# A change to a kernel

A Trainium2 kernel in raw Bass for eight cores. Each change is traced through the code before it is run; then its result is given, and at the end why.

## The inputs

From the reference program:

~~~python
kernel_name = 'mk_prb_d1_jaxref_4096_1995b4'
~~~

The reference program's inputs, by name, type and shape, before any split over the cores:

~~~text
L0_attn_x: float32 [1, 8192, 4096]
L0_attn_Wq: float32 [4096, 4096]
L0_attn_bq: float32 [4096]
L0_attn_Wk: float32 [4096, 4096]
L0_attn_bk: float32 [4096]
L0_attn_Wv: float32 [4096, 4096]
L0_attn_bv: float32 [4096]
L0_attn_bias_weight: float32 [16, 3]
L0_ffn_weight: float32 [4096, 4096]
~~~

## The kernel

This version passes the check below. Parts that the changes do not touch are left out, as marked.

~~~python
import contextlib
import math
import numpy as np
import ml_dtypes
import concourse.bass as bass
import concourse.mybir as mybir
F32 = mybir.dt.float32
BF16 = mybir.dt.bfloat16
A = mybir.AluOpType
AX = mybir.AxisListType.X
ACT = mybir.ActivationFunctionType
BF = ml_dtypes.bfloat16
L = 8192
DM = 4096
FS = 512
HD = 256
NM = 16
KCH = 32
NG = 8
NS = 16
MCN = 64
EPS = 1e-5
MAGIC = 12582912.0
KB = 1024
LA = 2
WSLOT = 12
# ... lines 27 to 48 left out
def host_constants():
    C, rev, met = _build_tables()
    biv = C[:, :, [4, 5, 6]]
    scale = 1.0 / math.sqrt(HD)
    bivf = np.ascontiguousarray(biv.transpose(2, 0, 1).reshape(3, 64)).astype(np.float32)
    rconst = np.tile(np.repeat(rev, 8)[None, :], (2, 1)).astype(np.float32)
    dconst = np.tile((scale * np.diag(rev * met)).reshape(1, 64), (2, 1)).astype(np.float32)
    return dict(bivf=bivf, rconst=rconst, dconst=dconst)
# ... lines 57 to 63 stand in the diff
    d_wv = nc.dram_tensor("wv", [NG, 128, 4, FS], F32, kind="ExternalInput").ap()
    d_wf = nc.dram_tensor("wf", [DM, DM], F32, kind="ExternalInput").ap()
# ... lines 66 to 73 left out
    d_out = nc.dram_tensor("out", [L, FS], F32, kind="ExternalOutput").ap()
    d_kscr = nc.dram_tensor("k_scr", [FS, L], BF16, kind="Internal").ap()
# ... lines 76 to 82 stand in the diff
    def at(name, shape, dtype, off):
        end = off + int(np.prod(shape[1:])) * mybir.dt.size(dtype)
        assert end <= ARENA_PP, (name, end)
        return nc.alloc_sbuf_tensor_at(name, shape, dtype, offset=base + off)
    RA, RB, RC, RD, RE, RF = (0, 32 * KB, 64 * KB + 256, 96 * KB + 256, 128 * KB + 256, 160 * KB + 256)
    RG = RF + 32 * KB
    wkT = at("wkT", [128, KCH, FS], BF16, RA)
# ... lines 90 to 93 left out
    wiT = at("wiT", [128, KCH, FS], BF16, RC)
    xn = [at(f"xn{i}", [128, KCH, 512], BF16, (RD, RE)[i]) for i in range(2)]
# ... lines 96 to 102 stand in the diff
    expS = [at(f"expS{i}", [128, 512], BF16, RF + 24 * KB + KB * i) for i in range(4)]
# ... lines 104 to 110 stand in the diff
        off = _pk[0]
        t = at(n, s, d, off)
        _pk[0] = off + ((int(np.prod(s[1:])) * mybir.dt.size(d) + 31) // 32) * 32
        return t
# ... lines 115 to 123 left out
    tmpr = sb("tmpr", [128, 4], F32)
    assert _pk[0] <= RG + 12 * KB
    _pk[0] = RG + 12 * KB
    stat = sb("stat", [128, NM, 4, 4], F32)
    sx_all = sb("sx_all", [128, 64], F32)
    rmul = sb("rmul", [128, 64], F32)
# ... lines 130 to 135 left out
    c_eps = sb("c_eps", [128, 1], F32)
    nmx = sb("nmx", [128, 4, NM], F32)
    nqk = sb("nqk", [128, 2], F32)
    nsr = sb("nsr", [128, 2], F32)
    eb = sb("eb", [128, 1], F32)
# ... lines 141 to 146 stand in the diff
    c_rc = at("c_rc", [2, 64], F32, RE + 16 * KB + 256)
    c_dc = at("c_dc", [2, 64], F32, RE + 16 * KB + 512)
# ... lines 149 to 152 left out
    pb = [es.enter_context(nc.psum_tensor(f"pb{i}", [128, 512], F32)) for i in range(8)]
    s_bank = (6, 4, 5)
    def sem(name):
        return es.enter_context(nc.semaphore(name))
    s_cst, s_abf, s_amm, s_tdma, s_ini = sem("CST"), sem("ABF"), sem("AMM"), sem("TDMA"), sem("INI")
# ... lines 158 to 169 stand in the diff
    s_sq, s_sqs, s_nm, s_nr = sem("SQUARE"), sem("SQSUM"), sem("NORMMM"), sem("NORMRED")
    s_nq, s_nsq, s_eb = sem("NORMMAX"), sem("NORMSQRT"), sem("EXPBIAS")
    s_kc = [sem(f"KCHUNK{i}") for i in range(8)]
    s_vc = [sem(f"VCHUNK{i}") for i in range(8)]
    s_one = sem("VONES")
    s_q2 = [sem(f"Q2LD{i}") for i in range(2)]
# ... lines 176 to 228 stand in the diff
        for k in range(3 if s < 2 else 6):
            if nwf < 64:
                per.insert(2 * k + 1, ("wf", 0, nwf))
                nwf += 1
# ... lines 233 to 267 stand in the diff
                            "(a p) t -> p a t", p=128)).then_inc(s_kc[c], 16)
        def v_chunk(h, c):
            e.dma_start(out=V_res[:, 8 * c:8 * c + 8, 0:HD],
                        in_=d_vscr[c * 1024:(c + 1) * 1024, h * HD:(h + 1) * HD].rearrange(
                            "(a p) f -> p a f", p=128)).then_inc(s_vc[c], 16)
        def q_load(s):
# ... lines 274 to 281 stand in the diff
        for c in range(7):
# ... lines 283 to 287 left out
        e.wait_ge(s_pg, 12 * 15 + 8)
        for c in range(7):
            v_chunk(0, c)
# ... lines 291 to 296 stand in the diff
            q_load(s + 1)
# ... lines 298 to 305 stand in the diff
                        if s >= 1:
                            e.wait_ge(s_yst[lc], 16 * s)
# ... lines 308 to 313 stand in the diff
            k_chunk(1, c)
            e.wait_ge(*pv_done(i))
            v_chunk(1, c)
        def y_load(lt, lc):
# ... lines 318 to 320 left out
            e.wait_ge(s_yst[lc], 16 * (lt + 1))
            e.dma_start(out=yt[lc][:, 0:HD], in_=d_y0[r:r + 128, :]).then_inc(s_yl[lc], 16)
            e.dma_start(out=yt[lc][:, HD:FS], in_=d_xsl[r:r + 128, HD:FS]).then_inc(s_yl[lc], 16)
# ... lines 324 to 332 stand in the diff
            if s + 1 < 2 * NS:
# ... lines 334 to 342 stand in the diff
        nv = [0]
        def then_self(inst):
            nv[0] += 1
            inst.then_inc(s_vself, 1)
        def wait_self():
            e.wait_ge(s_vself, nv[0])
# ... lines 349 to 353 left out
        then_self(e.tensor_mul(out=c_A[:], in0=pb[7][0:2, 0:64], in1=c_rc[:]))
        wait_self()
        then_self(e.tensor_add(out=c_A[:], in0=c_A[:], in1=c_dc[:]))
        then_self(e.tensor_copy(out=bqTb[:], in_=bqT[:]))
        wait_self()
        e.tensor_copy(out=c_Abf[:], in_=c_A[:]).then_inc(s_abf, 1)
# ... lines 360 to 421 stand in the diff
                e.wait_ge(s_nm, 4 * m + j - 1)
            e.tensor_tensor(out=sqs[j % 2][:], in0=sq[0][:], in1=sq[1][:], op=A.add).then_inc(s_sqs, 1)
# ... lines 424 to 439 stand in the diff
            e.tensor_copy(out=wqb[g % 2][:], in_=chunks(ring[pos["wq", 0, g] % 4], 512)).then_inc(s_wqc, 1)
# ... lines 441 to 475 stand in the diff
        then_self(e.reduce_max(out=nqk[:, 0:1], in_=nmx[:, 0:2, :].rearrange("p a b -> p (a b)"), axis=AX))
        e.reduce_max(out=nqk[:, 1:2], in_=nmx[:, 2:4, :].rearrange("p a b -> p (a b)"), axis=AX).then_inc(s_nq, 1)
        e.wait_ge(s_nsq, 1)
        then_self(e.tensor_mul(out=eb[:], in0=nsr[:, 0:1], in1=nsr[:, 1:2]))
# ... lines 480 to 482 left out
        def normalise(s):
# ... lines 484 to 487 left out
            for lc in range(4):
# ... lines 489 to 492 left out
                e.scalar_tensor_tensor(out=dst, in0=accs[:, lc, 0:HD], scalar=rec[:, lc:lc + 1], in1=dst,
                                       op0=A.mult, op1=A.add).then_inc(s_nrm, 1)
        def stats2_end(s):
            wait_self()
# ... lines 497 to 503 stand in the diff
            then_self(e.tensor_sub(out=tmpa[:], in0=hi, in1=mean))
# ... lines 505 to 510 left out
            then_self(e.tensor_scalar(out=sx_all[:, cols], in0=tmpa[:], scalar1=1.0 / 127.0, scalar2=1e-8,
                                      op0=A.mult, op1=A.max))
# ... lines 513 to 521 stand in the diff
            then_self(e.tensor_scalar_mul(out=s_wcol[:], in0=pb[7][:, 0:1], scalar1=1.0 / (DM * DM)))
# ... lines 523 to 527 left out
        def wi_group(t, g):
# ... lines 529 to 531 left out
            then_self(e.tensor_scalar(out=t, in0=t, scalar1=-1.0, scalar2=MAGIC, op0=A.max, op1=A.add))
# ... lines 533 to 555 stand in the diff
            for k, t in enumerate(tiles2[s]):
                n = pos2[t]
                src = ring[n % 3][:]
# ... lines 559 to 561 left out
                elif t[0] == "wf":
                    e.tensor_reduce(out=wfp[:, t[2]:t[2] + 1], in_=src, axis=AX, op=A.add,
                                    apply_absolute_value=True).then_inc(s_t2, 1)
# ... lines 565 to 585 stand in the diff
            e.wait_ge(s_yb, n + 1)
            e.scalar_tensor_tensor(out=yt[lc][:], in0=pb[7][:], scalar=sx_all[:, n:n + 1], in1=yt[lc][:],
                                   op0=A.mult, op1=A.add).then_inc(s_y, 1)
        for lt in range(NS):
# ... lines 590 to 596 left out
    def scalar_prog(e):
        for dst, src in ((c_bwT, d_bwT), (c_bivf, d_bivf), (c_rc, d_rc), (c_dc, d_dc), (bkT, d_bk), (bqT, d_bq)):
            e.dma_start(out=dst[:], in_=src).then_inc(s_cst, 16)
        e.wait_ge(s_abf, 1)
        e.wait_ge(s_ini, 1)
        for hh in range(2):
# ... lines 603 to 613 stand in the diff
            e.wait_ge(s_pg, n + 1)
            if n >= 4:
                e.wait_ge(s_ob[sl], 16 * (n // 4))
            src = pb[n % 6][:]
            if r < 8:
                b = (bkT if r < 4 else bqe)[:, r % 4:r % 4 + 1]
                e.activation(out=ob[sl][:], in_=src, func=ACT.Identity, bias=b).then_inc(s_ev, 1)
# ... lines 621 to 623 left out
                e.activation(out=sq[r % 2][:], in_=src, func=ACT.Square, bias=b).then_inc(s_sq, 1)
            else:
                e.copy(out=ob[sl][:], in_=src).then_inc(s_ev, 1)
# ... lines 627 to 629 left out
                dst = scr[(r % 4) * 128:(r % 4 + 1) * 128, m * 512:(m + 1) * 512]
# ... lines 631 to 653 stand in the diff
        e.wait_ge(s_bqm, 1)
        e.copy(out=bqe[:], in_=pb[7][:, 0:4]).then_inc(s_bqe, 1)
        for r in range(4):
            evict(0, r)
        for g in range(8):
            for kk in range(4):
                k = 4 * g + kk
                e.wait_ge(s_fold, k + 1)
                e.copy(out=wqT[:, k, :], in_=pb[6 + k % 2][:]).then_inc(s_fev, 1)
# ... lines 663 to 694 stand in the diff
                e.wait_ge(s_ac, 4 * s + lc + 1)
# ... lines 696 to 699 left out
                e.copy(out=accs[:, lc, :], in_=pb[lc][:, 0:HD + 1]).then_inc(s_ae, 1)
        for i in range(2 * NS * MCN):
# ... lines 702 to 705 left out
            e.activation(out=expS[i % 4][:], in_=pb[s_bank[i % 3]][:], func=ACT.Exp, bias=eb[:]).then_inc(s_ex, 1)
# ... lines 707 to 709 left out
    def tensor_prog(e):
# ... lines 711 to 714 left out
        for j in range(4):
            inst = e.matmul(pb[7][:, j:j + 1], c_T[:, (j // 2) * 128:(j // 2 + 1) * 128], bqTb[:, j:j + 1],
                            start=True, stop=True)
        inst.then_inc(s_bqm, 1)
        def bank_free(n):
            if n >= 6:
                e.wait_ge(s_ev, n - 5)
                k = n - 6
                m, r = divmod(k, 12)
                if r < 8:
                    e.wait_ge(s_sq, 8 * m + r + 1)
        def proj_group(m, r, w, k):
            n = 12 * m + r
            c = r % 4
            cols = slice(c * 128, (c + 1) * 128)
# ... lines 730 to 735 left out
        def streamed(m, r0, w, ready):
            for r in range(r0, r0 + 4):
                bank_free(12 * m + r)
            for g in range(8):
                ready(g)
                for k in range(4 * g, 4 * g + 4):
                    for r in range(r0, r0 + 4):
                        inst = proj_group(m, r, w, k)
                        if k == KCH - 1:
                            inst.then_inc(s_pg, 1)
        def by_group(m, r, w):
            bank_free(12 * m + r)
            for k in range(KCH):
                inst = proj_group(m, r, w, k)
            inst.then_inc(s_pg, 1)
        def norm_mm(m, j):
# ... lines 752 to 755 left out
            e.matmul(pb[6 + j % 2][:], ones_b[:], sqs[j % 2][:], start=True, stop=True).then_inc(s_nm, 1)
        def fold(g):
            e.wait_ge(s_wqc, g + 1)
            for kk in range(4):
# ... lines 760 to 764 left out
                for oc in range(4):
                    inst = e.matmul(pb[6 + k % 2][:, oc * 128:(oc + 1) * 128],
                                    wqb[g % 2][:, oc, kk * 128:(kk + 1) * 128],
# ... lines 768 to 788 stand in the diff
            e.wait_ge(s_fev, 4 * (g + 1))
        def v_ready0(g):
# ... lines 791 to 797 stand in the diff
                norm_mm(0, 0)
                norm_mm(0, 1)
                streamed(0, 8, wvT, v_ready0)
# ... lines 801 to 807 stand in the diff
                        norm_mm(m, r - 4)
                    if r in (8, 10):
                        norm_mm(m, r // 2 - 2)
        def qk(i):
# ... lines 812 to 814 left out
            if s in (0, NS) and mc % 8 == 0:
                e.wait_ge(s_kc[mc // 8], 16 * (s // NS + 1))
            if i == 0:
                e.wait_ge(s_nr, 4 * NM)
            if i == 1:
                e.wait_ge(s_ev, 12 * NM)
            if i >= 3:
                e.wait_ge(s_ex, i - 2)
            for d in range(2):
                inst = e.matmul(pb[s_bank[i % 3]][:], K_res[:, d, mc * 128:(mc + 1) * 128], q2[s % 2][:, d, :],
                                start=(d == 0), stop=(d == 1))
            inst.then_inc(s_sr, 1)
        def pv(i):
# ... lines 828 to 831 left out
            if s in (0, NS) and mc % 8 == 0:
                e.wait_ge(s_vc[mc // 8], 16 * (s // NS + 1))
            for lc in range(4):
                if mc == 0 and s:
                    e.wait_ge(s_ae, 4 * (s - 1) + lc + 1)
                inst = e.matmul(pb[lc][:, 0:HD + 1], expS[i % 4][:, lc * 128:(lc + 1) * 128], V_res[:, mc, 0:HD + 1],
                                start=(mc == 0), stop=(mc == MCN - 1))
                if mc == MCN - 1:
                    inst.then_inc(s_ac, 1)
            if mc < MCN - 1:
# ... lines 842 to 851 stand in the diff
                inst = e.matmul(pb[7][:], xi[lt % 2][:, k, lc * 128:(lc + 1) * 128], wiT[:, k, :],
                                start=(k == 0), stop=(k == KCH - 1))
            inst.then_inc(s_ff, 1)
# ... lines 855 to 857 left out
        for i in range(NI):
            s, mc = divmod(i, MCN)
            if i == WSLOT * MCN:
                e.wait_ge(s_wfs, 1)
                e.matmul(pb[7][:, 0:1], ones_f[:], wft[:], start=True, stop=True).then_inc(s_wfm, 1)
            if s >= NS and mc % 16 == 0:
                ffn(s - NS, mc // 16)
            if i + LA < NI:
# ... lines 866 to 881 stand in the diff
        e.dma_start(out=bv_bc[:], in_=d_bv[0:1, :].partition_broadcast(128)).then_inc(s_bvl, 16)
        e.wait_ge(s_bvl, 16)
        def y0_store(s):
            for lc in range(4):
# ... lines 886 to 914 stand in the diff
            e.wait_ge(s_nrm, 64 + n + 1)
            e.dma_start(out=d_out[r:r + 128, :], in_=yt[lc][:]).then_inc(s_out[lc], 16)
        def y_bias(lt, lc):
# ... lines 918 to 925 stand in the diff
                if lt:
# ... lines 927 to 935 stand in the diff
        block.sync(sync_prog)
# ... lines 937 to 940 left out
    return nc
# ... lines 942 to 948 stand in the diff
    bq = np.asarray(inputs["L0_attn_bq"], np.float32)
# ... lines 950 to 952 left out
    wf = np.ascontiguousarray(np.asarray(inputs["L0_ffn_weight"], np.float32))
# ... lines 954 to 956 left out
    for c in range(ncore):
# ... lines 958 to 964 stand in the diff
            wv=by_feature(wv[sl]),
            wf=wf,
# ... lines 967 to 975 left out
def assemble(results):
    return np.concatenate([np.asarray(r["out"]) for r in results],
                          axis=1).reshape(1, L, DM)
# ... lines 979 to 987 left out
~~~

## The check

Each version is built for the chip and then run in the instruction-level simulator with its race detector on. The run must end, and the outputs must be finite and agree with the reference within bounds. A version can fail by a data race, a semaphore race, a deadlock, NaN or inf, wrong values, a read of memory that it has not written, or a refusal by the build. The simulator fills memory that was never written with NaN and refuses most reads of bytes that still belong to an earlier tile.

## Change 1, to the kernel above

~~~diff
--- before.py
+++ after.py
@@ -57,7 +57,6 @@
 def build():
     nc = bass.Bass("TRN2", target_bir_lowering=False)
     d_x = nc.dram_tensor("x", [L, DM], F32, kind="ExternalInput").ap()
-    d_xt = nc.dram_tensor("xt", [NM, NG, 128, 8, 256], F32, kind="ExternalInput").ap()
     d_xsl = nc.dram_tensor("xsl", [L, FS], F32, kind="ExternalInput").ap()
     d_wq = nc.dram_tensor("wq", [NG, 128, 4, 512], F32, kind="ExternalInput").ap()
     d_wk = nc.dram_tensor("wk", [NG, 128, 4, FS], F32, kind="ExternalInput").ap()
@@ -76,7 +75,6 @@
     d_qscr = nc.dram_tensor("q_scr", [FS, L], BF16, kind="Internal").ap()
     d_vscr = nc.dram_tensor("v_scr", [L, FS], BF16, kind="Internal").ap()
     d_y0 = nc.dram_tensor("y0_scr", [L, HD], F32, kind="Internal").ap()
-    d_rows = nc.dram_tensor("rows_scr", [3, L], F32, kind="Internal").ap()
     ARENA_PP = 207 * KB + 512
     arena = nc.sbuf_tensor("arena", [128, ARENA_PP], mybir.dt.uint8).__enter__()
     base = nc.lookup_mloc(arena).addr
@@ -96,7 +94,10 @@
     xi = [at(f"xi{i}", [128, KCH, 512], BF16, (RD, RE)[i]) for i in range(2)]
     wqb = [at(f"wqb{i}", [128, 4, 512], BF16, RE + 4 * KB * i) for i in range(2)]
     ring = [at(f"ring{i}", [128, 2048], F32, RF + 8 * KB * i) for i in range(4)]
-    bc = [at(f"bc{i}", [128, 2, 256], F32, RG + 2 * KB * i) for i in range(2)]
+    ringb = [at(f"ringb{i}", [128, 2048], BF16, RF + 8 * KB * i) for i in range(4)]
+    first = [at(f"first{i}", [128, 2048], F32, RC + 8 * KB * i) for i in range(4)]
+    firstb = [at(f"firstb{i}", [128, 2048], BF16, RC + 8 * KB * i) for i in range(4)]
+    stg = at("stg", [128, 2048], BF16, RG)
     ob = [at(f"ob{i}", [128, 512], BF16, RG + 4 * KB + KB * i) for i in range(4)]
     sq = [at(f"sq{i}", [128, 512], BF16, RG + 8 * KB + KB * i) for i in range(2)]
     sqs = [at(f"sqs{i}", [128, 512], BF16, RG + 10 * KB + KB * i) for i in range(2)]
@@ -104,7 +105,6 @@
     q2 = [at(f"q2{i}", [128, 2, 512], BF16, RF + 28 * KB + 2 * KB * i) for i in range(2)]
     accs = at("accs", [128, 4, HD + 1], F32, RG + 4 * KB)
     xs = [at(f"xs{i}", [128, HD], F32, RE + KB * i) for i in range(4)]
-    bc2 = [at(f"bc2{i}", [128, 2, 256], F32, RG + 2 * KB * i) for i in range(2)]
     yt = [at(f"yt{i}", [128, FS], F32, RF + 16 * KB + 2 * KB * i) for i in range(4)]
     _pk = [RG + 8 * KB + 256]
     def sb(n, s, d):
@@ -141,6 +141,7 @@
     st_bn = sb("st_bn", [128, 48], F32)
     st_mv = sb("st_mv", [128, 4, 2], F32)
     st_sd = sb("st_sd", [128, 4], F32)
+    st_va = sb("st_va", [128, 4], F32)
     mx2 = sb("mx2", [128, 2, 4], F32)
     mn2 = sb("mn2", [128, 2, 4], F32)
     c_bivf = at("c_bivf", [3, 64], F32, RE + 16 * KB)
@@ -158,12 +159,11 @@
     s_bqm, s_bqe = sem("BQM"), sem("BQE")
     s_ld = [sem(f"LD{i}") for i in range(4)]
     s_vself, s_aself, s_pself = sem("VSELF"), sem("ASELF"), sem("PSELF")
-    s_tm = sem("TMSTATS")
     s_wkc, s_wvc, s_wqc = sem("WKCAST"), sem("WVCAST"), sem("WQCAST")
-    s_mv, s_sd, s_st = sem("MEANVAR"), sem("STDDEV"), sem("STATROW")
-    s_rowst = sem("ROWSTORE")
-    s_bc = [sem(f"ROWBC{i}") for i in range(2)]
-    s_ctr, s_xn = sem("CENTRED"), sem("XN")
+    s_tf = [sem(f"TMFIRST{i}") for i in range(4)]
+    s_mv, s_sd = sem("MEANVAR"), sem("STDDEV")
+    s_xnt = [sem(f"XNTOK{h}") for h in range(2)]
+    s_tr = [sem(f"XNTRANS{h}") for h in range(2)]
     s_fold, s_fev = sem("FOLD"), sem("FOLDEV")
     s_pg, s_ev = sem("PROJGROUP"), sem("PROJEV")
     s_ob = [sem(f"OBSTORE{i}") for i in range(4)]
@@ -176,53 +176,43 @@
     s_sr, s_ex, s_pv, s_ac, s_ae = sem("SCORE"), sem("EXP"), sem("PV"), sem("ACCDONE"), sem("ACCEV")
     s_l2 = [sem(f"L2LD{i}") for i in range(3)]
     s_t2 = sem("TILE2")
-    s_rr, s_rrst = sem("RROW"), sem("RROWST")
+    s_xit = [sem(f"XITOK{h}") for h in range(2)]
+    s_tx = [sem(f"XITRANS{h}") for h in range(2)]
     s_xs = [sem(f"XSLD{i}") for i in range(4)]
     s_xb, s_nrm = sem("XSBIAS"), sem("NORMALISED")
     s_yst = [sem(f"Y0ST{i}") for i in range(4)]
     s_bvl = sem("BVLD")
     s_wfs, s_wfm, s_wfc = sem("WFSUM"), sem("WFMM"), sem("WFCOL")
     s_l3 = [sem(f"L3LD{i}") for i in range(2)]
-    s_t3 = sem("TILE3")
-    s_bc2 = [sem(f"ROWBC2{i}") for i in range(2)]
     s_yl = [sem(f"YLD{i}") for i in range(4)]
     s_yb, s_y = sem("YBIAS"), sem("YFFN")
     s_ff = sem("FFNMM")
     s_out = [sem(f"OUTST{i}") for i in range(4)]
-    tiles = [("tm", 0, g) for g in range(8)]
-    for g in range(4):
-        tiles += [("wk", 0, 2 * g), ("wk", 0, 2 * g + 1), ("fm", 0, g)]
-    tiles += [("fm", 0, g) for g in range(4, 8)]
+    tiles = [("tm", 0, g) for g in range(4)]
+    tiles += [("wk", 0, g) for g in range(8)]
     tiles += [("wq", 0, g) for g in range(8)]
     tiles += [("wv", 0, g) for g in range(8)]
-    tiles += [("tm", 1, g) for g in range(8)]
-    for m in range(1, NM):
-        for g in range(8):
-            if m + 1 < NM and g < 4:
-                tiles += [("tm", m + 1, 2 * g), ("tm", m + 1, 2 * g + 1)]
-            tiles += [("fm", m, g)]
+    tiles += [("tm", m, g) for m in range(1, NM) for g in range(8)]
     pos = {t: n for n, t in enumerate(tiles)}
     def ring_free(t):
         if t[0] == "tm":
-            return s_tm, 8 * t[1] + t[2] + 1
-        if t[0] == "fm":
-            return s_xn, 8 * t[1] + t[2] + 1
+            u = 4 * t[1] + t[2] // 2
+            return (s_xnt[1], u + 1) if t[2] % 2 else (s_tr[1], 16 * (u + 1))
         if t[0] == "wq":
             return s_wqc, t[2] + 1
         return (s_wkc if t[0] == "wk" else s_wvc), t[2] + 1
     def landed(t):
+        if t[0] == "tm" and t[1] == 0 and t[2] >= 4:
+            return s_tf[t[2] - 4], 16
         n = pos[t]
         return s_ld[n % 4], 16 * (n // 4 + 1)
+    def tm_tile(m, g):
+        if m == 0 and g >= 4:
+            return first[g - 4], firstb[g - 4]
+        n = pos["tm", m, g]
+        return ring[n % 4], ringb[n % 4]
     def early_range(m, lc):
-        return m >= 2 and lc < 2
-    def centred_by_dve(m, g):
-        return m < 2 and g % 2 == 1
-    n_ctr, c = {}, 0
-    for m in range(NM):
-        for g in range(8):
-            if not centred_by_dve(m, g):
-                c += 1
-                n_ctr[m, g] = c
+        return m >= 2 and lc < 3
     tiles2, nwf = [], 0
     for s in range(NS):
         per = [("tm", s, g) for g in range(8) if not early_range(s, g // 2)]
@@ -233,35 +223,69 @@
         if s == WSLOT:
             per += [("wi", 0, g) for g in range(8)]
         if s > WSLOT:
-            per += [("fm", 0, g) for g in range(8) if g // 4 == s - WSLOT - 1]
+            per += [("xi", 0, g) for g in range(8) if g // 4 == s - WSLOT - 1]
         tiles2.append(per)
     assert nwf == 64
     flat2 = [t for per in tiles2 for t in per]
     pos2 = {t: n for n, t in enumerate(flat2)}
-    N2 = len(flat2)
-    last_wf = pos2["wf", 0, 63]
-    flat3 = [("fm", lt, g) for lt in range(1, NS) for g in range(8)]
+    others = [t for t in flat2 if t[0] != "xi"]
+    def ring2_free(t):
+        if t[0] == "xi":
+            return s_xit[1], 8 * t[1] + t[2] + 1
+        return s_t2, others.index(t) + 1
+    flat3 = [("xi", lt, g) for lt in range(1, NS) for g in range(8)]
     pos3 = {t: n for n, t in enumerate(flat3)}
     def pv_done(i):
         s, mc = divmod(i, MCN)
         return (s_ac, 4 * (s + 1)) if mc == MCN - 1 else (s_pv, 63 * s + mc + 1)
     def tile_src(t):
         kind, m, g = t
-        if kind == "tm":
+        if kind in ("tm", "xi"):
             r = (4 * m + g // 2) * 128
             return d_x[r:r + 128, (g % 2) * 2048:(g % 2 + 1) * 2048]
         if kind == "wf":
             return d_wf[(g // 2) * 128:(g // 2 + 1) * 128, (g % 2) * 2048:(g % 2 + 1) * 2048]
-        if kind == "fm":
-            return d_xt[m, g].rearrange("p a b -> p (a b)")
         return {"wk": d_wk, "wv": d_wv, "wq": d_wq, "wi": d_wfs}[kind][g].rearrange("p a b -> p (a b)")
     def chunks(t, width):
         return t[:].rearrange("p (a b) -> p a b", b=width)
     def sync_prog(e):
-        for n, t in enumerate(tiles):
+        def load(t):
+            n = pos[t]
             if n >= 4:
                 e.wait_ge(*ring_free(tiles[n - 4]))
             e.dma_start(out=ring[n % 4][:], in_=tile_src(t)).then_inc(s_ld[n % 4], 16)
+        def transpose_unit(m, lc):
+            u = 4 * m + lc
+            rowsl = slice(lc * 128, (lc + 1) * 128)
+            if lc == 0 and m == 1:
+                e.wait_ge(s_fold, 32)
+            if lc == 0 and m >= 2:
+                e.wait_ge(s_pg, 12 * (m - 1))
+            e.wait_ge(s_xnt[0], u + 1)
+            e.dma_start_transpose(out=xn[m % 2][:, 0:16, rowsl], in_=stg[:]).then_inc(s_tr[0], 16)
+            e.wait_ge(s_xnt[1], u + 1)
+            e.dma_start_transpose(out=xn[m % 2][:, 16:32, rowsl],
+                                  in_=tm_tile(m, 2 * lc)[1][:]).then_inc(s_tr[1], 16)
+        for g in range(4):
+            load(("tm", 0, g))
+        for g in range(4, 8):
+            e.dma_start(out=first[g - 4][:], in_=tile_src(("tm", 0, g))).then_inc(s_tf[g - 4], 16)
+        for lc in range(4):
+            transpose_unit(0, lc)
+            load(("wk", 0, 2 * lc))
+            load(("wk", 0, 2 * lc + 1))
+        for g in range(8):
+            load(("wq", 0, g))
+        for g in range(8):
+            load(("wv", 0, g))
+        for g in range(4):
+            load(("tm", 1, g))
+        for u in range(4, 4 * NM):
+            transpose_unit(u // 4, u % 4)
+            if u + 2 < 4 * NM:
+                m, lc = divmod(u + 2, 4)
+                load(("tm", m, 2 * lc))
+                load(("tm", m, 2 * lc + 1))
         def k_chunk(h, c):
             e.dma_start(out=K_res[:, :, c * 1024:(c + 1) * 1024],
                         in_=d_kscr[h * HD:(h + 1) * HD, c * 1024:(c + 1) * 1024].rearrange(
@@ -274,8 +298,8 @@
             h, lt = divmod(s, NS)
             e.dma_start(out=q2[s % 2][:], in_=d_qscr[h * HD:(h + 1) * HD, lt * 512:(lt + 1) * 512].rearrange(
                 "(a p) t -> p a t", p=128)).then_inc(s_q2[s % 2], 16)
-        e.wait_ge(s_xn, 8 * NM)
-        e.wait_ge(s_tm, 8 * NM)
+        for h in range(2):
+            e.wait_ge(s_tr[h], 16 * 4 * NM)
         e.wait_ge(s_pg, 12 * 15 + 4)
         for sl in range(4):
             e.wait_ge(s_ob[sl], 16 * (3 * 14 + 1))
@@ -291,6 +315,20 @@
         for sl in range(4):
             e.wait_ge(s_ob[sl], 16 * (3 * 16))
         v_chunk(0, 7)
+        def transpose_xi(t):
+            _, lt, g = t
+            lc, h = divmod(g, 2)
+            j = 8 * lt + g
+            if lt == 1 and g == 0:
+                for c in range(4):
+                    e.wait_ge(s_yst[c], 16 * NS)
+            if lt >= 2 and h == 0:
+                e.wait_ge(s_ff, 4 * (lt - 2) + lc + 1)
+            for q in range(2):
+                k0 = 16 * h + 8 * q
+                e.wait_ge(s_xit[q], j + 1)
+                e.dma_start_transpose(out=xi[lt % 2][:, k0:k0 + 8, lc * 128:(lc + 1) * 128],
+                                      in_=stg[:, q * 1024:(q + 1) * 1024]).then_inc(s_tx[q], 16)
         for s in range(NS):
             if s >= 1:
                 e.wait_ge(s_sr, MCN * s)
@@ -298,8 +336,10 @@
             for k, t in enumerate(tiles2[s]):
                 n = pos2[t]
                 if n >= 3:
-                    e.wait_ge(s_t2, n - 2)
+                    e.wait_ge(*ring2_free(flat2[n - 3]))
                 e.dma_start(out=ring[n % 3][:], in_=tile_src(t)).then_inc(s_l2[n % 3], 16)
+                if t[0] == "xi" and t[2] % 4:
+                    transpose_xi(flat2[n - 1])
                 if k == 2:
                     for lc in range(4):
                         r = s * 512 + lc * 128
@@ -308,6 +348,8 @@
                         else:
                             e.wait_ge(s_pg, 12 * NM)
                         e.dma_start(out=xs[lc][:], in_=d_xsl[r:r + 128, 0:HD]).then_inc(s_xs[lc], 16)
+            if tiles2[s][-1][0] == "xi":
+                transpose_xi(tiles2[s][-1])
         for c in range(8):
             i = 15 * MCN + 8 * c + 7
             e.wait_ge(s_sr, i + 1)
@@ -324,9 +366,10 @@
         def load3(t):
             n = pos3[t]
             if n >= 2:
-                e.wait_ge(s_t3, n - 1)
+                e.wait_ge(*ring2_free(flat3[n - 2]))
             e.dma_start(out=ring[n % 2][:], in_=tile_src(t)).then_inc(s_l3[n % 2], 16)
-        e.wait_ge(s_t2, N2)
+        e.wait_ge(s_t2, len(others))
+        e.wait_ge(s_xit[1], 8)
         for s in range(NS, 2 * NS):
             lt = s - NS
             e.wait_ge(s_sr, MCN * s)
@@ -334,9 +377,14 @@
                 q_load(s + 1)
             for lc in range(4):
                 if lt + 1 < NS:
-                    load3(("fm", lt + 1, 2 * lc))
-                    load3(("fm", lt + 1, 2 * lc + 1))
+                    load3(("xi", lt + 1, 2 * lc))
+                    if lc:
+                        transpose_xi(("xi", lt + 1, 2 * lc - 1))
+                    load3(("xi", lt + 1, 2 * lc + 1))
+                    transpose_xi(("xi", lt + 1, 2 * lc))
                 y_load(lt, lc)
+            if lt + 1 < NS:
+                transpose_xi(("xi", lt + 1, 7))
         for lc in range(4):
             e.wait_ge(s_out[lc], 16 * NS)
     def vector_prog(e):
@@ -360,62 +408,47 @@
         def range_half(src, g, last):
             then_self(e.reduce_max(out=mx2[:, g % 2, g // 2:g // 2 + 1], in_=src, axis=AX))
             e.tensor_reduce(out=mn2[:, g % 2, g // 2:g // 2 + 1], in_=src, axis=AX, op=A.min).then_inc(last, 1)
-        def stats_half(m, g):
-            e.wait_ge(*landed(("tm", m, g)))
-            if g % 2 == 0:
-                wait_self()
-            src = ring[pos["tm", m, g] % 4][:]
-            early = early_range(m, g // 2)
-            for i in range(4):
-                j = (g % 2) * 4 + i
-                inst = e.bn_stats(out=st_bn[:, j * 6:j * 6 + 6], in_=src[:, i * 512:(i + 1) * 512])
-                if i == 3 and not early:
-                    inst.then_inc(s_tm, 1)
-                else:
-                    then_self(inst)
-            if early:
-                range_half(src, g, s_tm)
-        def stats_row(m, lc):
-            wait_self()
-            e.wait_ge(s_tm, 8 * m + 2 * lc + 2)
-            if lc == 0 and m:
-                e.wait_ge(s_sd, m)
-            inst = e.bn_aggr(out=st_mv[:, lc, :], in_=st_bn[:])
-            if lc < 3:
-                then_self(inst)
-            else:
-                inst.then_inc(s_mv, 1)
-            if early_range(m, lc):
-                then_self(e.tensor_max(out=stat[:, m, 2, lc:lc + 1], in0=mx2[:, 0, lc:lc + 1],
-                                       in1=mx2[:, 1, lc:lc + 1]))
-                then_self(e.tensor_tensor(out=stat[:, m, 3, lc:lc + 1], in0=mn2[:, 0, lc:lc + 1],
-                                          in1=mn2[:, 1, lc:lc + 1], op=A.min))
-        def stats_end(m):
-            e.wait_ge(s_mv, m + 1)
-            then_self(e.tensor_copy(out=stat[:, m, 1, :], in_=st_mv[:, :, 0]))
-            e.wait_ge(s_sd, m + 1)
-            wait_self()
-            e.reciprocal(out=stat[:, m, 0, :], in_=st_sd[:]).then_inc(s_st, 1)
-        def centre(m, g):
-            t = chunks(ring[pos["fm", m, g] % 4], 256)
-            e.wait_ge(*landed(("fm", m, g)))
-            e.wait_ge(s_bc[g // 4], 16 * (m + 1))
-            then_self(e.tensor_tensor(out=t, in0=t, in1=bc[g // 4][:, 1:2, :].broadcast_to([128, 8, 256]),
-                                      op=A.subtract))
-        def scale(m, g):
-            t = chunks(ring[pos["fm", m, g] % 4], 256)
-            if centred_by_dve(m, g):
-                centre(m, g)
-                wait_self()
-            else:
-                e.wait_ge(s_ctr, n_ctr[m, g])
-            if g == 0 and m >= 2:
-                e.wait_ge(s_pg, 12 * (m - 1))
-            if m == 1 and g == 0:
-                e.wait_ge(s_fold, 32)
-            q, hf = g % 4, g // 4
-            e.tensor_tensor(out=xn[m % 2][:, 8 * q:8 * q + 8, hf * 256:(hf + 1) * 256], in0=t,
-                            in1=bc[hf][:, 0:1, :].broadcast_to([128, 8, 256]), op=A.mult).then_inc(s_xn, 1)
+        def moments(m, lc):
+            u = 4 * m + lc
+            if u:
+                e.wait_ge(s_mv, u)
+            for h in range(2):
+                e.wait_ge(*landed(("tm", m, 2 * lc + h)))
+                src = tm_tile(m, 2 * lc + h)[0]
+                for i in range(4):
+                    j = h * 4 + i
+                    then_self(e.bn_stats(out=st_bn[:, j * 6:j * 6 + 6], in_=src[:, i * 512:(i + 1) * 512]))
+            wait_self()
+            if u >= 4:
+                e.wait_ge(s_sd, u - 3)
+            e.bn_aggr(out=st_mv[:, lc, :], in_=st_bn[:]).then_inc(s_mv, 1)
+        def spread(m, lc):
+            if not early_range(m, lc):
+                return
+            for h in range(2):
+                src = tm_tile(m, 2 * lc + h)[0][:]
+                then_self(e.reduce_max(out=mx2[:, h, lc:lc + 1], in_=src, axis=AX))
+                then_self(e.tensor_reduce(out=mn2[:, h, lc:lc + 1], in_=src, axis=AX, op=A.min))
+            wait_self()
+            then_self(e.tensor_max(out=stat[:, m, 2, lc:lc + 1], in0=mx2[:, 0, lc:lc + 1], in1=mx2[:, 1, lc:lc + 1]))
+            then_self(e.tensor_tensor(out=stat[:, m, 3, lc:lc + 1], in0=mn2[:, 0, lc:lc + 1],
+                                      in1=mn2[:, 1, lc:lc + 1], op=A.min))
+        def normed_tokens(m, lc):
+            u = 4 * m + lc
+            e.wait_ge(s_mv, u + 1)
+            then_self(e.tensor_copy(out=stat[:, m, 1, lc:lc + 1], in_=st_mv[:, lc, 0:1]))
+            e.wait_ge(s_sd, u + 1)
+            then_self(e.reciprocal(out=stat[:, m, 0, lc:lc + 1], in_=st_sd[:, lc:lc + 1]))
+            wait_self()
+            halves = tm_tile(m, 2 * lc), tm_tile(m, 2 * lc + 1)
+            for h in range(2):
+                if u:
+                    e.wait_ge(s_tr[h], 16 * u)
+                if h:
+                    e.wait_ge(s_xnt[0], u + 1)
+                e.tensor_scalar(out=halves[0][1][:] if h else stg[:], in0=halves[h][0][:],
+                                scalar1=stat[:, m, 1, lc:lc + 1], scalar2=stat[:, m, 0, lc:lc + 1],
+                                op0=A.subtract, op1=A.mult).then_inc(s_xnt[h], 1)
         def norm_sum(m, j):
             e.wait_ge(s_sq, 8 * m + 2 * j + 2)
             if 4 * m + j >= 2:
@@ -424,16 +457,15 @@
         def norm_max(m, j):
             e.wait_ge(s_nm, 4 * m + j + 1)
             e.reduce_max(out=nmx[:, j, m:m + 1], in_=pb[6 + j % 2][:], axis=AX).then_inc(s_nr, 1)
+        moments(0, 0)
+        for lc in range(1, 4):
+            moments(0, lc)
+            normed_tokens(0, lc - 1)
+        normed_tokens(0, 3)
         for g in range(8):
-            stats_half(0, g)
-            if g % 2:
-                stats_row(0, g // 2)
-        stats_end(0)
-        for g in range(8):
-            scale(0, g)
-        norm_sum(0, 0)
-        norm_sum(0, 1)
-        for g in range(8):
+            if g == 2:
+                norm_sum(0, 0)
+                norm_sum(0, 1)
             e.wait_ge(*landed(("wq", 0, g)))
             if g >= 2:
                 e.wait_ge(s_fold, 4 * (g - 1))
@@ -441,35 +473,43 @@
         for j in range(2, 4):
             norm_sum(0, j)
             norm_max(0, j - 2)
-        for g in range(8):
-            stats_half(1, g)
-            if g % 2:
-                stats_row(1, g // 2)
-        stats_end(1)
+        moments(1, 0)
+        normed_tokens(1, 0)
+        moments(1, 1)
         for m in range(NM):
-            for g in range(8):
-                if m + 2 < NM and g < 4:
-                    stats_half(m + 2, 2 * g)
-                    stats_half(m + 2, 2 * g + 1)
-                    stats_row(m + 2, g)
-                if m and g == 0:
-                    norm_max(m - 1, 2)
-                    norm_max(m - 1, 3)
-                if m + 1 < NM:
-                    scale(m + 1, g)
-                if m and g == 0:
-                    norm_sum(m, 0)
-                if m and g == 1:
-                    norm_sum(m, 1)
-                if m and g == 3:
-                    norm_max(m, 0)
-                    norm_sum(m, 2)
-                if m and g == 5:
-                    norm_max(m, 1)
+            if m + 1 < NM:
+                normed_tokens(m + 1, 1)
+            if m != 1:
+                norm_max(max(m - 1, 0), 2)
+                norm_max(max(m - 1, 0), 3)
+            if m + 1 < NM:
+                moments(m + 1, 2)
+                spread(m + 1, 2)
+            if m:
+                norm_sum(m, 0)
+            if m + 1 < NM:
+                normed_tokens(m + 1, 2)
+            if m:
+                norm_sum(m, 1)
+            if m + 1 < NM:
+                moments(m + 1, 3)
+                spread(m + 1, 3)
+            if m:
+                norm_max(m, 0)
+                norm_sum(m, 2)
+            if m + 1 < NM:
+                normed_tokens(m + 1, 3)
+            if m:
+                norm_max(m, 1)
             if m + 2 < NM:
-                stats_end(m + 2)
+                moments(m + 2, 0)
+                spread(m + 2, 0)
             if m:
                 norm_sum(m, 3)
+            if m + 2 < NM:
+                normed_tokens(m + 2, 0)
+                moments(m + 2, 1)
+                spread(m + 2, 1)
         norm_max(NM - 1, 2)
         norm_max(NM - 1, 3)
         e.wait_ge(s_nr, 4 * NM)
@@ -497,7 +537,7 @@
             mean, rstd = stat[:, s, 1, :], stat[:, s, 0, :]
             hi, lo = stat[:, s, 2, :], stat[:, s, 3, :]
             cols = slice(4 * s, 4 * s + 4)
-            late = slice(2, 4) if early_range(s, 0) else slice(0, 4)
+            late = slice(3, 4) if early_range(s, 0) else slice(0, 4)
             then_self(e.tensor_max(out=hi[:, late], in0=mx2[:, 0, late], in1=mx2[:, 1, late]))
             then_self(e.tensor_tensor(out=lo[:, late], in0=mn2[:, 0, late], in1=mn2[:, 1, late], op=A.min))
             wait_self()
@@ -513,9 +553,9 @@
             wait_self()
             then_self(e.reciprocal(out=tmpr[:], in_=sx_all[:, cols]))
             wait_self()
-            e.tensor_mul(out=rmul[:, cols], in0=tmpr[:], in1=rstd).then_inc(s_rr, 1)
+            then_self(e.tensor_mul(out=rmul[:, cols], in0=tmpr[:], in1=rstd))
         def weight_mean():
-            e.wait_ge(s_t2, last_wf + 1)
+            e.wait_ge(*ring2_free(("wf", 0, 63)))
             e.reduce_sum(out=wft[:], in_=wfp[:], axis=AX).then_inc(s_wfs, 1)
         def weight_scale():
             e.wait_ge(s_wfm, 1)
@@ -533,23 +573,18 @@
             wait_self()
             e.tensor_scalar(out=wiT[:, 4 * g:4 * g + 4, :], in0=t, scalar1=MAGIC, scalar2=None,
                             op0=A.subtract).then_inc(s_t2, 1)
-        def xi_group(t, lt, g, done):
-            q, hf = g % 4, g // 4
-            if q == 0:
-                e.wait_ge(s_bc2[hf], 16 * (lt + 1))
-            then_self(e.tensor_tensor(out=t, in0=t, in1=bc2[hf][:, 0:1, :].broadcast_to([128, 8, 256]),
-                                      op=A.subtract))
-            wait_self()
-            then_self(e.tensor_tensor(out=t, in0=t, in1=bc2[hf][:, 1:2, :].broadcast_to([128, 8, 256]),
-                                      op=A.mult))
-            wait_self()
-            if g == 0 and lt >= 2:
-                e.wait_ge(s_ff, 4 * (lt - 1))
-            if g == 0 and lt == 1:
-                for lc in range(4):
-                    e.wait_ge(s_yst[lc], 16 * NS)
-            e.tensor_scalar(out=xi[lt % 2][:, 8 * q:8 * q + 8, hf * 256:(hf + 1) * 256], in0=t, scalar1=MAGIC,
-                            scalar2=MAGIC, op0=A.add, op1=A.subtract).then_inc(done, 1)
+        def xi_tile(t, lt, g):
+            j = 8 * lt + g
+            lc = g // 2
+            then_self(e.tensor_scalar(out=t[:], in0=t[:], scalar1=stat[:, lt, 1, lc:lc + 1],
+                                      scalar2=rmul[:, 4 * lt + lc:4 * lt + lc + 1], op0=A.subtract, op1=A.mult))
+            wait_self()
+            for q in range(2):
+                cols = slice(q * 1024, (q + 1) * 1024)
+                if j:
+                    e.wait_ge(s_tx[q], 16 * j)
+                e.tensor_scalar(out=stg[:, cols], in0=t[:, cols], scalar1=MAGIC, scalar2=MAGIC, op0=A.add,
+                                op1=A.subtract).then_inc(s_xit[q], 1)
         for s in range(NS):
             if s == WSLOT:
                 weight_scale()
@@ -565,21 +600,21 @@
                 elif t[0] == "wi":
                     wi_group(chunks(ring[n % 3], 512), t[2])
                 else:
-                    xi_group(chunks(ring[n % 3], 256), 0, t[2], s_t2)
+                    xi_tile(ring[n % 3], 0, t[2])
                 if k == 0 and s:
                     normalise(s - 1)
                 if t == ("tm", s, 7):
-                    e.wait_ge(s_t2, n + 1)
+                    e.wait_ge(*ring2_free(t))
                     stats2_end(s)
                 if t == ("wf", 0, 63):
                     weight_mean()
-        e.wait_ge(s_rr, NS)
+        wait_self()
         then_self(e.tensor_scalar_mul(out=sx_all[:], in0=sx_all[:], scalar1=s_wcol[:]))
         wait_self()
         def xi_next(lt, g):
-            n = pos3["fm", lt, g]
+            n = pos3["xi", lt, g]
             e.wait_ge(s_l3[n % 2], 16 * (n // 2 + 1))
-            xi_group(chunks(ring[n % 2], 256), lt, g, s_t3)
+            xi_tile(ring[n % 2], lt, g)
         def ffn_out(lt, lc):
             n = 4 * lt + lc
             e.wait_ge(s_ff, n + 1)
@@ -603,11 +638,12 @@
             for dd in range(16):
                 e.dma_start(out=c_T[8 * dd:8 * dd + 8, hh * 128 + 8 * dd:hh * 128 + 8 * dd + 8],
                             in_=c_Abf[hh:hh + 1, 0:64]).then_inc(s_tdma, 16)
-        def std(m):
-            e.wait_ge(s_mv, m + 1)
-            if m:
-                e.wait_ge(s_st, m)
-            e.activation(out=st_sd[:], in_=st_mv[:, :, 1], func=ACT.Sqrt, bias=c_eps[:]).then_inc(s_sd, 1)
+        def std(m, lc):
+            u = 4 * m + lc
+            e.wait_ge(s_mv, u + 1)
+            if u >= 4:
+                e.wait_ge(s_xnt[0], u - 3)
+            e.activation(out=st_sd[:, lc:lc + 1], in_=st_mv[:, lc, 1:2], func=ACT.Sqrt, bias=c_eps[:]).then_inc(s_sd, 1)
         def evict(m, r):
             n = 12 * m + r
             sl = n % 4
@@ -631,23 +667,8 @@
             else:
                 dst = d_vscr[m * 512 + (r - 8) * 128:m * 512 + (r - 7) * 128, :]
             e.dma_start(out=dst, in_=ob[sl][:]).then_inc(s_ob[sl], 16)
-        rows = d_rows.rearrange("k (m c p) -> k m p c", c=4, p=128)
-        def row_store(m):
-            e.wait_ge(s_st, m + 1)
-            for k in range(2):
-                e.dma_start(out=rows[k, m], in_=stat[:, m, k, :],
-                            allow_slow_non_contiguous=True).then_inc(s_rowst, 16)
-        def bc_load(m, hf):
-            e.wait_ge(s_rowst, 32 * (m + 1))
-            if m:
-                e.wait_ge(s_xn, 8 * (m - 1) + 4 * (hf + 1))
-            c0 = m * 512 + hf * 256
-            e.dma_start(out=bc[hf][:], in_=d_rows[0:2, c0:c0 + 256].partition_broadcast(128)
-                        ).then_inc(s_bc[hf], 16)
-        std(0)
-        row_store(0)
-        bc_load(0, 0)
-        bc_load(0, 1)
+        for lc in range(4):
+            std(0, lc)
         for g in range(8):
             e.wait_ge(*landed(("wk", 0, g)))
             e.copy(out=wkT[:, 4 * g:4 * g + 4, :], in_=chunks(ring[pos["wk", 0, g] % 4], 512)).then_inc(s_wkc, 1)
@@ -663,32 +684,31 @@
         e.wait_ge(s_bqe, 1)
         for g in range(8):
             e.wait_ge(*landed(("wv", 0, g)))
+            if g == 0:
+                for h in range(2):
+                    e.wait_ge(s_tr[h], 16 * 4)
             e.copy(out=wvT[:, 4 * g:4 * g + 4, :], in_=chunks(ring[pos["wv", 0, g] % 4], 512)).then_inc(s_wvc, 1)
-            if g == 1:
+            if g == 3:
                 for r in range(4, 8):
                     evict(0, r)
+        std(1, 0)
+        std(1, 1)
         for r in range(8, 12):
             evict(0, r)
         for m in range(1, 3):
-            std(m)
-            row_store(m)
-            bc_load(m, 0)
-            if m == 1:
-                bc_load(m, 1)
+            for lc in range(4):
+                if (m, lc) in ((1, 2), (1, 3), (2, 0), (2, 1)):
+                    std(m, lc)
         for m in range(1, NM):
             for r in range(12):
                 if r == 11 and m == NM - 1:
                     e.wait_ge(s_nq, 1)
                     e.activation(out=nsr[:], in_=nqk[:], func=ACT.Sqrt).then_inc(s_nsq, 1)
                 evict(m, r)
-                if r == 0 and m + 1 < NM:
-                    bc_load(m + 1, 1)
-                if r == 6 and m + 2 < NM:
-                    std(m + 2)
-                if r == 8 and m + 2 < NM:
-                    row_store(m + 2)
-                if r == 10 and m + 2 < NM:
-                    bc_load(m + 2, 0)
+                if r in (1, 4) and m + 1 < NM:
+                    std(m + 1, 2 if r == 1 else 3)
+                if r in (7, 9) and m + 2 < NM:
+                    std(m + 2, 0 if r == 7 else 1)
         e.wait_ge(s_eb, 1)
         def acc_evict(s):
             for lc in range(4):
@@ -768,21 +788,11 @@
                                     c_T[:, (oc // 2) * 128:(oc // 2 + 1) * 128],
                                     start=(oc == 0), stop=(oc == 3))
                 inst.then_inc(s_fold, 1)
-        def k_first():
-            for r in range(4):
-                bank_free(r)
-            for hf in range(2):
-                cols = slice(hf * 256, (hf + 1) * 256)
-                for k in range(KCH):
-                    if k % 8 == 0:
-                        e.wait_ge(s_xn, 4 * hf + k // 8 + 1)
-                    if hf == 0 and k % 4 == 0:
-                        e.wait_ge(s_wkc, k // 4 + 1)
-                    for r in range(4):
-                        inst = e.matmul(pb[r][:, cols], wkT[:, k, r * 128:(r + 1) * 128], xn[0][:, k, cols],
-                                        start=(hf == 0 and k == 0), stop=(hf == 1 and k == KCH - 1))
-                        if hf == 1 and k == KCH - 1:
-                            inst.then_inc(s_pg, 1)
+        def tokens_ready(m):
+            for h in range(2):
+                e.wait_ge(s_tr[h], 16 * 4 * (m + 1))
+        def k_ready0(g):
+            e.wait_ge(s_wkc, g + 1)
         def q_ready0(g):
             if g + 1 < 8:
                 fold(g + 1)
@@ -791,7 +801,8 @@
             e.wait_ge(s_wvc, g + 1)
         for m in range(NM):
             if m == 0:
-                k_first()
+                tokens_ready(0)
+                streamed(0, 0, wkT, k_ready0)
                 fold(0)
                 streamed(0, 4, wqT, q_ready0)
                 e.wait_ge(s_fev, 32)
@@ -801,7 +812,7 @@
                 norm_mm(0, 2)
                 norm_mm(0, 3)
             else:
-                e.wait_ge(s_xn, 8 * (m + 1))
+                tokens_ready(m)
                 for r in range(12):
                     by_group(m, r, (wkT, wqT, wvT)[r // 4])
                     if r in (4, 5):
@@ -842,10 +853,10 @@
                 inst.then_inc(s_pv, 1)
         def ffn(lt, lc):
             n = 4 * lt + lc
-            if lt == 0 and lc == 0:
-                e.wait_ge(s_t2, N2)
-            if lt and lc % 2 == 0:
-                e.wait_ge(s_t3, 8 * (lt - 1) + 4 * (lc // 2 + 1))
+            if n == 0:
+                e.wait_ge(*ring2_free(("wi", 0, 7)))
+            for q in range(2):
+                e.wait_ge(s_tx[q], 16 * (8 * lt + 2 * lc + 2))
             if n:
                 e.wait_ge(s_y, n)
             for k in range(KCH):
@@ -866,16 +877,6 @@
                 qk(i + LA)
             pv(i)
     def gpsimd_prog(e):
-        rows = d_rows.rearrange("k (m c p) -> k m p c", c=4, p=128)
-        for m in range(NM):
-            for g in range(8):
-                if centred_by_dve(m, g):
-                    continue
-                t = chunks(ring[pos["fm", m, g] % 4], 256)
-                e.wait_ge(*landed(("fm", m, g)))
-                e.wait_ge(s_bc[g // 4], 16 * (m + 1))
-                e.tensor_tensor(out=t, in0=t, in1=bc[g // 4][:, 1:2, :].broadcast_to([128, 8, 256]),
-                                op=A.subtract).then_inc(s_ctr, 1)
         e.wait_ge(s_pg, 12 * 15 + 8)
         e.memset(V_res[:, :, HD:HD + 2], 1.0).then_inc(s_one, 1)
         e.wait_ge(s_nr, 4 * NM)
@@ -886,29 +887,12 @@
                 r = s * 512 + lc * 128
                 e.wait_ge(s_nrm, 4 * s + lc + 1)
                 e.dma_start(out=d_y0[r:r + 128, :], in_=xs[lc][:]).then_inc(s_yst[lc], 16)
-        def r_store(s):
-            e.wait_ge(s_rr, s + 1)
-            e.dma_start(out=rows[2, s], in_=rmul[:, 4 * s:4 * s + 4],
-                        allow_slow_non_contiguous=True).then_inc(s_rrst, 16)
-        def bc2_load(lt, hf):
-            e.wait_ge(s_rrst, 16 * (lt + 1))
-            if lt == 1:
-                e.wait_ge(s_t2, pos2["fm", 0, 4 * hf + 3] + 1)
-            if lt >= 2:
-                e.wait_ge(s_t3, 8 * (lt - 2) + 4 * (hf + 1))
-            c0 = lt * 512 + hf * 256
-            e.dma_start(out=bc2[hf][:], in_=d_rows[1:3, c0:c0 + 256].partition_broadcast(128)
-                        ).then_inc(s_bc2[hf], 16)
         for s in range(NS):
             if s:
                 y0_store(s - 1)
             for lc in range(4):
                 e.wait_ge(s_xs[lc], 16 * (s + 1))
                 e.tensor_tensor(out=xs[lc][:], in0=xs[lc][:], in1=bv_bc[:, 0:HD], op=A.add).then_inc(s_xb, 1)
-            r_store(s)
-            if s == WSLOT - 1:
-                bc2_load(0, 0)
-                bc2_load(0, 1)
         def out_store(lt, lc):
             n = 4 * lt + lc
             r = lt * 512 + lc * 128
@@ -918,8 +902,6 @@
             e.wait_ge(s_yl[lc], 32 * (lt + 1))
             e.tensor_tensor(out=yt[lc][:, HD:FS], in0=yt[lc][:, HD:FS], in1=bv_bc[:, HD:FS],
                             op=A.add).then_inc(s_yb, 1)
-        bc2_load(1, 0)
-        bc2_load(1, 1)
         y0_store(NS - 1)
         for lt in range(NS):
             for lc in range(4):
@@ -927,9 +909,6 @@
                     out_store(lt - 1, lc)
             for lc in range(4):
                 y_bias(lt, lc)
-            if 2 <= lt + 2 < NS:
-                bc2_load(lt + 2, 0)
-                bc2_load(lt + 2, 1)
         for lc in range(4):
             out_store(NS - 1, lc)
     with nc.Block() as block:
@@ -942,7 +921,6 @@
 def make_in_maps(inputs, ncore=8):
     cst = host_constants()
     x = np.ascontiguousarray(np.asarray(inputs["L0_attn_x"], np.float32).reshape(L, DM))
-    xt = np.ascontiguousarray(x.reshape(NM, 2, 256, 4, 8, 128).transpose(0, 1, 3, 5, 4, 2)).reshape(NM, NG, 128, 8, 256)
     wq = np.asarray(inputs["L0_attn_Wq"], np.float32)
     wk = np.asarray(inputs["L0_attn_Wk"], np.float32)
     wv = np.asarray(inputs["L0_attn_Wv"], np.float32)
@@ -958,7 +936,6 @@
         sl = slice(FS * c, FS * (c + 1))
         m = dict(
             x=x,
-            xt=xt,
             xsl=np.ascontiguousarray(x[:, sl]),
             wq=np.ascontiguousarray(wq[sl].reshape(4, 128, NG, 512).transpose(2, 1, 0, 3)),
             wk=by_feature(wk[sl]),
~~~

### Trace

1. Hunks, in order.
- `d_xt` and `d_rows` go.
- `bc`/`bc2` become `stg` (RG, 4 KB). `ringb` aliases `ring`; `first`/`firstb` sit at RC. `st_va` is added.
- Semaphores: TMSTATS, STATROW, ROWSTORE, ROWBC, CENTRED, XN, RROW, RROWST, TILE3 and ROWBC2 go; TMFIRST, XNTOK, XNTRANS, XITOK and XITRANS come.
- `tiles` loses "fm"; `ring_free` and `landed` are rewritten, and `tm_tile` is new. `early_range` goes from `lc < 2` to `lc < 3`.
- `tiles2` holds "xi" instead of "fm"; `ring2_free` and `others` are new.
- `sync_prog`: loads interleave with DMA transposes (`transpose_unit`, `transpose_xi`).
- `vector_prog`: `moments`, `spread`, `normed_tokens` and `xi_tile` replace stats, scale and `xi_group`.
- `scalar_prog`: `std` per unit, no row stores; the wv cast waits on `s_tr`; `evict(0, 4..7)` moves to g == 3.
- `tensor_prog`: `tokens_ready`, `k_ready0`, new `ffn` waits.
- `gpsimd_prog`: centring, `r_store` and `bc2_load` go. `make_in_maps` drops `xt`.

2. Space. `st_va` adds 16 bytes padded to 32, and nobody uses it. The part of the packed area declared in lines 130 to 135 is left out, so the total cannot be formed; growth is 32 bytes. `stg` takes 128x2048 bf16 = 4096 bytes, RG to RG+4 KB, ending where `ob` begins.

3. Do the aliased bytes collide in `normed_tokens`? For h=0 it reads `halves[0][0]` (f32) and writes `stg`. For h=1 it reads `halves[1][0]` and writes `halves[0][1]`, the first 4 KB of the even tile, after `e.wait_ge(s_xnt[0], u + 1)`. No operand overlaps its own output. The sync queue transposes `tm_tile(m, 2 * lc)[1]`, that same even tile. `ring_free` for an even tile is `s_tr[1] >= 16*(u+1)`, after the transpose; for an odd tile it is `s_xnt[1] >= u+1`, after its last reader. `spread` reads both tiles earlier, and the `wait_self()` in `normed_tokens` orders it. Closed.

4. Is `stg` overwritten while being transposed? Unit u waits `s_tr[h] >= 16*u`, that is, transposes 0..u-1 have fully landed. This also keeps two increments of one `s_tr` from being in flight: transpose u+1 needs `s_xnt[h] >= u+2`, issued only after `s_tr[h]` reached 16*(u+1). The Trainium skill's DMA page requires the full 16 count per transfer, and that holds here. Every transpose is issued from one queue, so its rule against two transposing streams is kept.

5. Scalar operands and statistics. `bn_aggr` for u >= 4 waits `s_sd >= u-3`, the `std` that read the column four units earlier. `std` waits `s_xnt[0] >= u-3`, past the reciprocal that read `st_sd`. Mean and rstd go to `stat` by `then_self`, then `wait_self()`, then are used as fp32 pointer scalars. Both scalars share a dtype. Closed.

6. Does phase 1 lock up? First trips: vector does moments 0, moments 1, normed 0, and so on; scalar does std 0..3 first; sync transposes unit 0, then wk 0 (n=4) waits `s_tr[1] >= 16`. These progress.
 Start of m=1: scalar does std(1,0) and std(1,1) after the eighth wv cast; tile ("tm",1,0) at n=28 waits `s_wvc >= 5`. Fine.
 Middle, m=5: std(6,2) at r=1 needs `moments(6,2)`, whose tile loads after transpose unit 24, which needs `s_pg >= 60`, that is, all of m=4; `bank_free` for n=59 asks only `s_ev >= 54`. std(7,0) at r=7 needs `moments(7,0)`, which vector issues before `norm_sum(5,3)`. No cycle appears in the printed lines. Last, m=14 issues std(15,2) and std(15,3), completing 64.

7. RC holds `first` until its transposes end. The wv cast waits `s_tr[h] >= 64` before g=0. For xn[1], `s_fold >= 32` guards `wqb`. Layout: out[:, k, t] with feature k*128+p matches the removed `xt` order. How the builder splits a [128,2048] source into [128,16,128] is not stated in the Trainium skill; the element counts agree.

8. Next, the phase 2 tile lists, since `early_range` now drops more tiles. `per = [("tm", s, g) for g in range(8) if not early_range(s, g // 2)]`: s=0,1 give 8 tiles; s>=2 gives only g=6,7. Insertion of wf: 3 each for s=0,1 (6), then 6 each for s=2..10 (60), then 4 at s=11 (64). The assert `nwf == 64` holds, and no wf remains from s=12 on.
- s=2: inserts at 1, 3, then past the end: 8 tiles.
- s=11: 6 tiles.
- s=12: 2 + 8 wi = 10.
- s=13: g // 4 == 0, 2 + 4 xi = 6.
- s=14: g // 4 == 1, 6.
- s=15: g // 4 == 2 matches no g in 0..7, so 2 tiles: ("tm",15,6), ("tm",15,7).

9. Does anything depend on list length? In `sync_prog`, inside `for k, t in enumerate(tiles2[s])`, stands `if k == 2:` and under it the loop with `e.dma_start(out=xs[lc][:], in_=d_xsl[r:r + 128, 0:HD]).then_inc(s_xs[lc], 16)`. For s=15, k takes 0 and 1 only. Before the change s=15 had g=4..7, so k reached 2. Now the four `xs` loads of s=15 are never issued.

10. Consequence. `s_xs[lc]` gets 16 for each of s=0..14, ending at 240. In `gpsimd_prog` at s=15: `y0_store(14)`, then `e.wait_ge(s_xs[lc], 16 * (s + 1))`, which asks 256. No other printed line increments `s_xs`. GpSimd stops there, so `y0_store(NS - 1)` never runs and `s_yst[lc]` stays at 240. Sync then reaches `transpose_xi(("xi", 1, 0))`, whose `lt == 1 and g == 0` branch waits `s_yst[c] >= 16 * NS` = 256, and stops as well. Tensor's `ffn(1, ...)` waits on `s_tx`, and the outputs never finish. Schedule does not matter here.

11. Remaining places. `others` counts tm, wf and wi, each incrementing `s_t2` once; `ring2_free` for xi uses `s_xit[1] >= j+1`. In `xi_tile`, `s_tx[q] >= 16*j` protects each half of `stg`. `transpose_xi` calls at s=13 and s=14 cover xi 0..3 and 4..7 once each. `ffn(0,lc)` waits `s_tx >= 16*(2lc+2)`, both half-rows. At s=15, load n waits on xi slots already consumed. These close.

12. Weighing. Nothing found earlier breaks on printed lines, apart from the transpose call's shape handling, which stays unconfirmed. The missing `xs` load at s=15 is certain: a wait for 256 on a semaphore that tops out at 240. The forecast is a hang.

Verdict before the run: it deadlocks (chance of passing: 3 in 100).

### Result

The version deadlocked.

~~~text
DeadlockException: Deadlock detected!
simulate(): machine quiescent with 5 timeline(s) still parked — deadlock:
  Core 0: PL is stuck at I-40676 (EventSemaphore, just before kernel.py:895): XSLD0 (Sem174) is 240 and must be >= 256. Everything found on this core that adds to it has run; SP I-1127 (DMACopy, kernel.py:350) is the last in program order.
  Core 0: PE is stuck at I-30082 (EventSemaphore, just before kernel.py:863): YFFN (Sem195) is 0 and must be >= 1. DVE I-5379 (TensorScalarPtr, kernel.py:622) would add 1, but comes 24 instructions after I-5355, where DVE is stuck; 63 more instructions would add to it.
  Core 0: ACT is stuck at I-11525 (EventSemaphore, just before kernel.py:726): SCORE (Sem161) is 1042 and must be >= 1043. PE I-30117 (Matmult, kernel.py:835) would add 1, but comes 35 instructions after I-30082, where PE is stuck; 1005 more instructions would add to it.
  Core 0: SP is stuck at I-1200 (EventSemaphore, just after kernel.py:370): Y0ST0 (Sem180) is 240 and must be >= 256. PL I-40685 (DMACopy, kernel.py:889) would add 16, but comes 9 instructions after I-40676, where PL is stuck.
  Core 0: DVE is stuck at I-5355 (EventSemaphore, just before kernel.py:533): XSBIAS (Sem178) is 60 and must be >= 61. PL I-40677 (TensorTensor, kernel.py:895) would add 1, but comes 1 instruction after I-40676, where PL is stuck; 3 more instructions would add to it.
~~~

## Trying a fix

Steps 9 and 10 found this fault: the load under `if k == 2:` is skipped at s=15. XSLD0 at 240 against 256 stops PL; Y0ST0 at 240 stops SP and XSBIAS at 60 stops DVE. YFFN and then SCORE stop PE and ACT.

~~~diff
--- before.py
+++ after.py
@@ -341,5 +341,5 @@
                 if t[0] == "xi" and t[2] % 4:
                     transpose_xi(flat2[n - 1])
-                if k == 2:
+                if k == min(2, len(tiles2[s]) - 1):
                     for lc in range(4):
                         r = s * 512 + lc * 128
~~~

Lists of six or more tiles keep k=2; s=15 uses k=1, so every `s_xs` reaches 256. Its `s_yst` wait for 240 needs `normalise(14)`, which follows tile k=0, already loaded, so no new cycle forms. The main risk is the third phase, which the hang hid: the left-out vector order there, and the transpose layout, whose values are compared only at the end. Chance of passing: 86 in 100.

The patched version passed the check.

The run confirms that the missing loads at s = 15 were the fault and that the third phase finishes with values within bounds; the patched version was not run on a chip. The patch cures the fault. It adds no line to the code and gives up no part of the change; at s = 15 the four waits on `s_yst` that stand before the loads now run with them. Fifteen slots issue their four loads where they did, and only the two-tile slot issues them after its second tile. No other printed loop carries this slip.

## Why change 1 failed

A wait for at least a count ends only if the code issues enough increments to reach it. The rule comes from the code: the loads of `xs` under `if k == 2:` are the only printed lines that raise `s_xs`. What protected them before was the old `lc < 2`, which left the last slot four tiles. A chip would hang too; the Trainium skill's page "Debugging Trainium Hangs" names unsatisfiable semaphore waits as a cause.

The trace in hindsight. Steps 8 to 10 decided it, with the true cause.

Step 10 misses on one point. It has "Tensor's `ffn(1, ...)` waits on `s_tx`", but tensor never gets that far: the message has PE stopped at YFFN 0 of 1, which is `e.wait_ge(s_y, n)` with n = 1, so in `ffn(0, 1)`. The step also leaves out DVE, stuck at XSBIAS 60 of 61.

Step 7 rests on the left-out line placing `wvT`. Its doubt about the transpose's shape is settled for the simulator by the patched version, which keeps those calls. Step 6 says that `bank_free` for n=59 "asks only `s_ev >= 54`". There k = 53 is m = 4, r = 5, so it also waits `s_sq >= 38`; the forecast does not turn on that. The trace names no second fault, and the passing run shows none.

To carry over. When a change shortens a list whose loop carries side work at a fixed index, as `if k == 2:` does here, compute the shortest list's length and check that the index is still reached in every slot whose semaphore is awaited.
